# A change to a kernel

A Trainium2 kernel in raw Bass. Each change is traced through the code before it is run; then its result is given, and at the end why.

## The reference

~~~python
import numpy as np
import jax
import jax.numpy as jnp
def _softmax(x, axis=-1):
    return jax.nn.softmax(x, axis=axis)
def _gelu(x):
    return jax.nn.gelu(x, approximate=True)
def _silu(x):
    return jax.nn.silu(x)
def _sigmoid(x):
    return jax.nn.sigmoid(x)
def _layernorm(x, axis=-1, eps=1e-05):
    m = jnp.mean(x, axis=axis, keepdims=True)
    v = jnp.var(x, axis=axis, keepdims=True)
    return (x - m) / jnp.sqrt(v + eps)
def _scatter_add(tgt, idx, src, axis=0):
    return tgt.at[idx].add(src)
def _segment_sum(src, seg, n):
    return jax.ops.segment_sum(src, seg, n)
kernel_name = 'mk_adj_resnorm_d2_adj_r2_4facb4'
def setup_inputs(seed: int=0):
    np.random.seed(seed)
    _w = jnp.asarray
    def _rec_inputs():
        import jax
        import jax.numpy as jnp
        _gk = jax.random.key(seed)
        x = -0.0005207 + 1.001 * jax.random.normal(jax.random.fold_in(_gk, 1), (4096, 128), jnp.float32)
        _w = (1.0 + jnp.arange(4096, dtype=jnp.float32)) ** (-0.5)
        _w = _w / _w.mean()
        _pij = jnp.clip(0.000976562 * _w[:, None] * _w[None, :], 0.0, 1.0)
        _a = jax.random.uniform(jax.random.fold_in(_gk, 2), (4096, 4096)) < _pij
        adj = _a.astype(jnp.int32)
        return (x, adj)
    x, adj = _rec_inputs()
    def _L0_gnn_setup():
        import jax, jax.numpy as jnp
        import numpy as np
        N, D = (8192, 128)
        key = jax.random.key(seed)
        k1, k2 = jax.random.split(key)
        x = jax.random.normal(k1, (N, D), dtype=jnp.float32)
        adj = jax.random.randint(k2, (N, N), 0, 2, dtype=jnp.int32)
        return {'x': x, 'adj': adj}
    _L0_gnn_all = _L0_gnn_setup()
    _L0_gnn_in = {k: v for k, v in _L0_gnn_all.items() if k in ()}
    del _L0_gnn_all
    def _L1_gnn_setup():
        import jax, jax.numpy as jnp
        import numpy as np
        N = 4096
        D_IN = 128
        D_HID = 128
        D_OUT = 128
        key = jax.random.key(seed)
        k_x, k_a, k0, k1, k2, k3 = jax.random.split(key, 6)
        x = jax.random.normal(k_x, (N, D_IN), dtype=jnp.float32)
        adj_matrix = jax.random.randint(k_a, (N, N), 0, 2, dtype=jnp.int32)
        s0 = 1.0 / np.sqrt(D_IN)
        s1 = 1.0 / np.sqrt(D_HID)
        w_self_0 = jax.random.uniform(k0, (D_HID, D_IN), jnp.float32, -s0, s0)
        w_neigh_0 = jax.random.uniform(k1, (D_HID, D_IN), jnp.float32, -s0, s0)
        w_self_1 = jax.random.uniform(k2, (D_OUT, D_HID), jnp.float32, -s1, s1)
        w_neigh_1 = jax.random.uniform(k3, (D_OUT, D_HID), jnp.float32, -s1, s1)
        return {'x': x, 'adj_matrix': adj_matrix, 'w_self_0': w_self_0, 'w_neigh_0': w_neigh_0, 'w_self_1': w_self_1, 'w_neigh_1': w_neigh_1}
    _L1_gnn_all = _L1_gnn_setup()
    _L1_gnn_in = {k: v for k, v in _L1_gnn_all.items() if k in ('w_self_0', 'w_neigh_0', 'w_self_1', 'w_neigh_1')}
    del _L1_gnn_all
    return {'x': x, 'adj': adj, 'L1_gnn_w_self_0': _L1_gnn_in['w_self_0'], 'L1_gnn_w_neigh_0': _L1_gnn_in['w_neigh_0'], 'L1_gnn_w_self_1': _L1_gnn_in['w_self_1'], 'L1_gnn_w_neigh_1': _L1_gnn_in['w_neigh_1']}
def reference(x, adj, L1_gnn_w_self_0, L1_gnn_w_neigh_0, L1_gnn_w_self_1, L1_gnn_w_neigh_1):
    import jax
    import jax.numpy as jnp
    def _L0_gnn_ref(x, adj):
        import jax, jax.numpy as jnp
        import numpy as np
        N, D = (8192, 128)
        a = adj.astype(x.dtype)
        return x + jnp.matmul(a, x)
    def _L1_gnn_ref(x, adj_matrix, w_self_0, w_neigh_0, w_self_1, w_neigh_1):
        import jax, jax.numpy as jnp
        import numpy as np
        N = 4096
        D_IN = 128
        D_HID = 128
        D_OUT = 128
        A = adj_matrix.astype(x.dtype)
        def layer(h, w_self, w_neigh):
            neigh = A @ h
            return jax.nn.relu(h @ w_self.T + neigh @ w_neigh.T)
        h = layer(x, w_self_0, w_neigh_0)
        return layer(h, w_self_1, w_neigh_1)
    x = _layernorm(x + _L0_gnn_ref(x, adj), axis=-1)
    x = _layernorm(x + _L1_gnn_ref(x, adj, L1_gnn_w_self_0, L1_gnn_w_neigh_0, L1_gnn_w_self_1, L1_gnn_w_neigh_1), axis=-1)
    return x
_drawn_inputs = setup_inputs
def setup_inputs(seed=0):
    import zlib
    import numpy as np
    out = dict(_drawn_inputs(seed))
    spreads = {}
    factors = {}
    for name, (base, spread) in spreads.items():
        noise = np.random.default_rng([zlib.crc32(name.encode()), seed]).standard_normal(out[name].shape)
        drawn = base * np.exp(spread * noise) if base else spread * noise
        out[name] = jnp.asarray(drawn.astype(out[name].dtype))
    for name, factor in factors.items():
        out[name] = (out[name] * factor).astype(out[name].dtype)
    return out
~~~

## The kernel

This version passes the check below.

~~~python
from contextlib import ExitStack
import concourse.bass as bass
from concourse import mybir
F32 = mybir.dt.float32
F16 = mybir.dt.float16
BF16 = mybir.dt.bfloat16
F8 = mybir.dt.float8e4
I32 = mybir.dt.int32
U32 = mybir.dt.uint32
ALU = mybir.AluOpType
ACT = mybir.ActivationFunctionType
AX = mybir.AxisListType
P = 128
N = 4096
D = 128
TILES = N // P
GT = 4
GW = GT * P
GROUPS = N // GW
CHUNKS = TILES // GT
CW = GT * GW
NCHUNK = GROUPS * CHUNKS
SLOTS = 3
HELD = 4
EPS = 1e-5
SPLIT_EXP = 14
EXP_MASK = 0x7F800000
EXP_ONE = 1 << 23
def held_schedule():
    order = [(g, j) for last in range(GROUPS) for g in range(HELD) for j in range(GROUPS)
             if max(g, j) == last]
    order.sort(key=lambda b: (max(b), 0 if b[1] < max(b) else 1, b[0], b[1]))
    at, n = {}, 0
    for s in range(1, GROUPS):
        for c in range(1, CHUNKS, 2):
            if n < len(order):
                g, j = order[n]
                if g < s and (j < s - 1 or (j == s - 1 and c >= 5)):
                    at[(s, c)] = order[n]
                    n += 1
    return at, sorted(order[n:])
def graph_layers(nc, x, adj_t, wn0, wn0_t, ws0_t, w1_t, x1_dram, out):
    held_at, held_rest = held_schedule()
    held_first, held_last = {}, {}
    for b in [held_at[k] for k in sorted(held_at)] + held_rest:
        held_first.setdefault(b[0], b)
        held_last[b[0]] = b
    with ExitStack() as ctx:
        def sb(name, shape, dt):
            return ctx.enter_context(nc.sbuf_tensor(name, shape, dt))
        def sem(name):
            return ctx.enter_context(nc.semaphore(name))
        a8 = sb("a8", [P, GROUPS, TILES, GW], F8)
        stage = sb("stage", [P, SLOTS, CW], I32)
        xparts = sb("xparts", [P, TILES, 2 * D], F16)
        gparts = sb("gparts", [P, TILES, 2 * D], F16)
        rows = sb("rows", [P, TILES, D], F32)
        turned = sb("turned", [P, GW], F32)
        junk = sb("junk", [P, CW // 2], BF16)
        wn0t_sb = sb("wn0t_sb", [P, D], F32)
        ws0t_sb = sb("ws0t_sb", [P, D], F32)
        w1t_sb = sb("w1t_sb", [P, 2 * D], F32)
        ident = sb("ident", [P, P], F32)
        ones = sb("ones", [P, P], F32)
        peaks = sb("peaks", [P, 16], F32)
        bound = sb("bound", [P, 4], F32)
        brow = sb("brow", [P, 4], F32)
        clamped = sb("clamped", [P, 4], F32)
        expo = sb("expo", [P, 4], I32)
        scale = sb("scale", [P, 4], F32)
        inv = sb("inv", [P, 4], F32)
        two_sx = sb("two_sx", [P, 1], F32)
        eps_sx = sb("eps_sx", [P, 1], F32)
        eps_t = sb("eps_t", [P, 1], F32)
        stats = sb("stats", [P, GT, 6], F32)
        mv = sb("mv", [P, GT, 2], F32)
        std = sb("std", [P, GT], F32)
        rstd = sb("rstd", [P, GT], F32)
        widest = sb("widest", [P, NCHUNK], F32)
        ps = ctx.enter_context(nc.psum_tensor("ps", [P, 8, GW], F32))
        sums1 = ps[:, 0:2, :].rearrange("p b (t c) -> p (b t) c", t=2)
        MA, MB = 2, 3
        def acc_bank(g):
            return 4 + g if g < HELD else (0, 1, 4, 5)[g - HELD]
        P3_BANKS = (0, 1, 6, 7)
        g1 = xparts[:].bitcast(F32)
        x_in = [sem(f"x_in{q}") for q in range(4)]
        w_in = sem("w_in")
        adj_in = [sem(f"adj_in{k}") for k in range(SLOTS)]
        consts_ready = sem("consts_ready")
        bound_ready = sem("bound_ready")
        act_chain = sem("act_chain")
        dve_chain = sem("dve_chain")
        peaks_ready = sem("peaks_ready")
        peaks_turned = sem("peaks_turned")
        row_ready = sem("row_ready")
        spread = sem("spread")
        scale_ready = sem("scale_ready")
        x_hi = sem("x_hi")
        x_lo = sem("x_lo")
        cast_done = sem("cast_done")
        checked = sem("checked")
        pass1_done = sem("pass1_done")
        pass1_read = sem("pass1_read")
        var_ready = sem("var_ready")
        std_ready = sem("std_ready")
        x1_ready = sem("x1_ready")
        x1_turned = sem("x1_turned")
        x1t_ready = sem("x1t_ready")
        x1_stored = sem("x1_stored")
        g0_done = sem("g0_done")
        rt_done = sem("rt_done")
        rt_copied = sem("rt_copied")
        g0_hi = sem("g0_hi")
        g0_lo = sem("g0_lo")
        pass2_done = sem("pass2_done")
        h1_summed = sem("h1_summed")
        h1_ready = sem("h1_ready")
        g1u_done = sem("g1u_done")
        g1_copied = sem("g1_copied")
        u_copied = sem("u_copied")
        g1_peak = sem("g1_peak")
        g1_hi = sem("g1_hi")
        g1_lo = sem("g1_lo")
        x1_back = [sem(f"x1_back{h}") for h in range(2)]
        pass3_done = sem("pass3_done")
        pass3_read = sem("pass3_read")
        var3_ready = sem("var3_ready")
        std3_ready = sem("std3_ready")
        out_ready = sem("out_ready")
        out_stored = sem("out_stored")
        by_node = lambda t: t.rearrange("(n p) d -> p n d", p=P)
        x_nodes, x1_nodes, out_nodes = by_node(x), by_node(x1_dram), by_node(out)
        block = ctx.enter_context(nc.Block())
        @block.sync
        def _(sp):
            q = TILES // 4
            for k in range(4):
                sp.dma_start(rows[:, k * q:(k + 1) * q, :], x_nodes[:, k * q:(k + 1) * q, :]).then_inc(x_in[k], 16)
            sp.dma_start(turned[:, 0:D], wn0).then_inc(w_in, 16)
            sp.dma_start(wn0t_sb[:], wn0_t).then_inc(w_in, 16)
            sp.dma_start(ws0t_sb[:], ws0_t).then_inc(w_in, 16)
            sp.dma_start(w1t_sb[:], w1_t).then_inc(w_in, 16)
            for n in range(SLOTS):
                sp.dma_start(stage[:, n, :], adj_t[n]).then_inc(adj_in[n], 16)
            rounds = (NCHUNK - SLOTS) // SLOTS
            with sp.Fori(0, rounds) as r:
                for k in range(SLOTS):
                    sp.wait_ge(cast_done, r * SLOTS + (k + 1))
                    sp.wait_ge(checked, r * SLOTS + (k + 1))
                    sp.dma_start(stage[:, k, :], adj_t[bass.ds(r * SLOTS + (SLOTS + k), 1)].rearrange("o p c -> p (o c)")
                                 ).then_inc(adj_in[k], 16)
            for n in range(SLOTS + rounds * SLOTS, NCHUNK):
                sp.wait_ge(cast_done, n - SLOTS + 1)
                sp.wait_ge(checked, n - SLOTS + 1)
                sp.dma_start(stage[:, n % SLOTS, :], adj_t[n]).then_inc(adj_in[n % SLOTS], 16)
            half = TILES // 2
            for h in range(2):
                sp.wait_ge(g1_hi, GROUPS // 2 * (h + 1))
                sp.wait_ge(g1_lo, GROUPS // 2 * (h + 1))
                sp.wait_ge(x1_stored, 16 * GROUPS)
                sp.dma_start(g1[:, h * half:(h + 1) * half, :], x1_nodes[:, h * half:(h + 1) * half, :]
                             ).then_inc(x1_back[h], 16)
            stores = 0
            for t in range(TILES):
                if t % GT == GT - 1 and t < TILES - GT:
                    sp.wait_ge(out_ready, t + 1)
                    sp.dma_start(out_nodes[:, t + 1 - GT:t + 1, :], rows[:, t + 1 - GT:t + 1, :]).then_inc(out_stored, 16)
                    stores += 1
                elif t >= TILES - GT:
                    sp.wait_ge(out_ready, t + 1)
                    sp.dma_start(out_nodes[:, t:t + 1, :], rows[:, t:t + 1, :]).then_inc(out_stored, 16)
                    stores += 1
            sp.wait_ge(out_stored, 16 * stores)
        @block.gpsimd
        def _(pool):
            nc.gpsimd.memset(ident[:], 0.0).then_inc(consts_ready, 1)
            nc.gpsimd.memset(ones[:], 1.0).then_inc(consts_ready, 1)
            nc.gpsimd.memset(eps_t[:], EPS).then_inc(consts_ready, 1)
            pool.wait_ge(consts_ready, 3)
            nc.gpsimd.affine_select(out=ident[:], in_=ident[:], compare_op=ALU.not_equal, fill=1.0, base=0,
                                    pattern=[[-1, P]], channel_multiplier=1).then_inc(consts_ready, 1)
        @block.scalar
        def _(act):
            act.wait_ge(w_in, 16 * 4)
            nc.scalar.activation(turned[:, D:2 * D], turned[:, 0:D], ACT.Square, accum_out=peaks[:, 15:16]).then_inc(act_chain, 1)
            act.wait_ge(act_chain, 1)
            nc.scalar.activation(bound[:, 1:2], peaks[:, 15:16], ACT.Sqrt, scale=float(D)).then_inc(bound_ready, 1)
            def cast(n):
                act.wait_ge(adj_in[n % SLOTS], 16 * (n // SLOTS + 1))
                g, c = divmod(n, CHUNKS)
                nc.scalar.activation(a8[:, g, c * GT:(c + 1) * GT, :],
                                     stage[:, n % SLOTS, :].rearrange("p (t i) -> p t i", t=GT),
                                     ACT.Copy, saturate=False).then_inc(cast_done, 1)
            def group_std(s):
                act.wait_ge(var_ready, s + 1)
                nc.scalar.activation(std[:], mv[:, :, 1], ACT.Sqrt, bias=eps_sx[:]).then_inc(std_ready, 1)
            def copy_x1t(s):
                act.wait_ge(x1_turned, s + 1)
                nc.scalar.activation(turned[:], ps[:, MA, :], ACT.Copy).then_inc(x1t_ready, 1)
                act.wait_ge(x1_ready, s + 1)
                act.dma_start(x1_nodes[:, s * GT:(s + 1) * GT, :], rows[:, s * GT:(s + 1) * GT, :]).then_inc(x1_stored, 16)
            def split_g0(s):
                act.wait_ge(g0_done, s + 1)
                nc.scalar.activation(gparts[:, s * GT:(s + 1) * GT, 0:D], ps[:, MB, :].rearrange("p (t d) -> p t d", t=GT),
                                     ACT.Copy, scale=scale[:, 1:2]).then_inc(g0_hi, 1)
            def copy_rt(s):
                act.wait_ge(rt_done, s + 1)
                act.wait_ge(x1_stored, 16 * (s + 1))
                nc.scalar.activation(rows[:, s * GT:(s + 1) * GT, :].rearrange("p t d -> p (t d)"), ps[:, MA, :],
                                     ACT.Copy).then_inc(rt_copied, 1)
            def split_x(c):
                nc.scalar.activation(xparts[:, c * GT:(c + 1) * GT, 0:D], rows[:, c * GT:(c + 1) * GT, :],
                                     ACT.Copy, scale=scale[:, 0:1]).then_inc(x_hi, 1)
            for s in range(GROUPS):
                for c in range(CHUNKS):
                    cast(s * CHUNKS + c)
                    if s == 0:
                        if c == 0:
                            act.wait_ge(scale_ready, 1)
                        split_x(c)
                    elif c == 0:
                        group_std(s - 1)
                    elif c == 1:
                        copy_x1t(s - 1)
                    elif c == 3:
                        split_g0(s - 1)
                        copy_rt(s - 1)
            group_std(GROUPS - 1)
            copy_x1t(GROUPS - 1)
            split_g0(GROUPS - 1)
            copy_rt(GROUPS - 1)
            for g in range(GROUPS):
                act.wait_ge(h1_summed, g + 1)
                if g == 0:
                    act.wait_ge(rt_done, GROUPS)
                else:
                    act.wait_ge(g1u_done, g)
                nc.scalar.activation(turned[:], rows[:, g * GT:(g + 1) * GT, :].rearrange("p t d -> p (t d)"),
                                     ACT.Relu).then_inc(h1_ready, 1)
                act.wait_ge(g1u_done, g + 1)
                nc.scalar.activation(g1[:, g * GT:(g + 1) * GT, :], ps[:, MA, :].rearrange("p (t d) -> p t d", t=GT),
                                     ACT.Copy).then_inc(g1_copied, 1)
                act.wait_ge(h1_ready, g + 1)
                nc.scalar.activation(rows[:, g * GT:(g + 1) * GT, :], ps[:, MB, :].rearrange("p (t d) -> p t d", t=GT),
                                     ACT.Copy).then_inc(u_copied, 1)
            act.wait_ge(scale_ready, 2)
            act.wait_ge(pass2_done, GROUPS)
            act.wait_ge(g1_copied, GROUPS)
            for g in range(GROUPS):
                nc.scalar.activation(gparts[:, g * GT:(g + 1) * GT, 0:D], g1[:, g * GT:(g + 1) * GT, :],
                                     ACT.Copy, scale=scale[:, 2:3]).then_inc(g1_hi, 1)
            for t in range(TILES):
                act.wait_ge(var3_ready, t + 1)
                nc.scalar.activation(std[:, 0:1], mv[:, 0, 1:2], ACT.Sqrt, bias=eps_t[:]).then_inc(std3_ready, 1)
        @block.tensor
        def _(pe):
            def turn_peaks(cols, banks_free):
                for sem_, value in banks_free:
                    pe.wait_ge(sem_, value)
                for k, col in enumerate(cols):
                    mm = pe.matmul(ps[0:1, MA, k * P:(k + 1) * P], bound[:, col:col + 1], ident[:], start=True, stop=True)
                mm.then_inc(peaks_turned, 1)
            def spread_peaks(count, n):
                pe.wait_ge(row_ready, n)
                pe.matmul(ps[:, MB, 0:count], ones[0:1, :], brow[0:1, 0:count], start=True, stop=True).then_inc(spread, 1)
            def pass1_chunk(s, c):
                pe.wait_ge(cast_done, s * CHUNKS + c + 1)
                if s == 0:
                    pe.wait_ge(x_lo, c + 1)
                elif c == 0:
                    pe.wait_ge(pass1_read, s)
                for j in range(c * GT, (c + 1) * GT):
                    for t in range(GT):
                        mm = pe.matmul(sums1[:, t, :], a8[:, s, j, t * P:(t + 1) * P], xparts[:, j, :],
                                       start=(j == 0 and t % 2 == 0), stop=(j == TILES - 1), skip_group_check=True)
                if c == CHUNKS - 1:
                    mm.then_inc(pass1_done, 1)
            def turn_x1(s):
                pe.wait_ge(x1_ready, s + 1)
                if s >= 1:
                    pe.wait_ge(rt_copied, s)
                for t in range(GT):
                    mm = pe.transpose(ps[:, MA, t * P:(t + 1) * P], rows[:, s * GT + t, :], ident[:])
                mm.then_inc(x1_turned, 1)
            def small_products0(s):
                pe.wait_ge(x1t_ready, s + 1)
                if s >= 1:
                    pe.wait_ge(g0_lo, s)
                for t in range(GT):
                    mm = pe.matmul(ps[:, MB, t * P:(t + 1) * P], turned[:, t * P:(t + 1) * P], wn0t_sb[:],
                                   start=True, stop=True)
                mm.then_inc(g0_done, 1)
                pe.matmul(ps[:, MA, :], ws0t_sb[:], turned[:], start=True, stop=True).then_inc(rt_done, 1)
            def pass2_block(g, jg):
                pe.wait_ge(g0_lo, jg + 1)
                first = held_first[g] == (g, jg) if g < HELD else jg == 0
                last = held_last[g] == (g, jg) if g < HELD else jg == GROUPS - 1
                for j in range(jg * GT, (jg + 1) * GT):
                    for part in range(2):
                        mm = pe.matmul(ps[:, acc_bank(g), :], gparts[:, j, part * D:(part + 1) * D], a8[:, g, j, :],
                                       start=(first and j == jg * GT and part == 0),
                                       stop=(last and j == jg * GT + GT - 1 and part == 1))
                if last:
                    mm.then_inc(pass2_done, 1)
            def small_products1(g):
                pe.wait_ge(h1_ready, g + 1)
                if g == 0:
                    pe.wait_ge(rt_copied, GROUPS)
                else:
                    pe.wait_ge(u_copied, g)
                for part, bank in enumerate((MA, MB)):
                    for t in range(GT):
                        mm = pe.matmul(ps[:, bank, t * P:(t + 1) * P], turned[:, t * P:(t + 1) * P],
                                       w1t_sb[:, part * D:(part + 1) * D], start=True, stop=True)
                mm.then_inc(g1u_done, 1)
            pe.wait_ge(consts_ready, 4)
            pe.wait_ge(w_in, 16 * 4)
            turn_peaks((0, 1), [(peaks_ready, 1), (bound_ready, 1)])
            spread_peaks(2, 1)
            for s in range(GROUPS):
                for c in range(CHUNKS):
                    pass1_chunk(s, c)
                    if s and c == 0:
                        turn_x1(s - 1)
                    if s and c == 2:
                        small_products0(s - 1)
                    if (s, c) in held_at:
                        pass2_block(*held_at[(s, c)])
            first_rest = [b for b in held_rest if b[1] < GROUPS - 1]
            last_rest = [b for b in held_rest if b[1] == GROUPS - 1]
            half = len(first_rest) // 2
            for b in first_rest[:half]:
                pass2_block(*b)
            turn_x1(GROUPS - 1)
            for b in first_rest[half:]:
                pass2_block(*b)
            small_products0(GROUPS - 1)
            for g, jg in last_rest:
                pass2_block(g, jg)
                if g >= 1:
                    small_products1(g - 1)
            for g in range(HELD, GROUPS):
                if g >= HELD + 2:
                    pe.wait_ge(h1_summed, g - HELD - 2 + 1)
                else:
                    pe.wait_ge(pass1_read, GROUPS)
                for jg in range(GROUPS):
                    pass2_block(g, jg)
                small_products1(g - 1)
            small_products1(GROUPS - 1)
            turn_peaks((2,), [(peaks_ready, 2), (g1_copied, GROUPS)])
            pe.wait_ge(u_copied, GROUPS)
            spread_peaks(1, 2)
            for t in range(TILES):
                bank = P3_BANKS[t % 4]
                if t >= 4:
                    pe.wait_ge(pass3_read, t - 3)
                else:
                    pe.wait_ge(h1_summed, GROUPS)
                for j in range(TILES):
                    if t == 0 and j % GT == 0:
                        pe.wait_ge(g1_lo, j // GT + 1)
                    mm = pe.matmul(ps[:, bank, 0:2 * D], a8[:, t // GT, j, (t % GT) * P:(t % GT + 1) * P], gparts[:, j, :],
                                   start=(j == 0), stop=(j == TILES - 1))
                mm.then_inc(pass3_done, 1)
        @block.vector
        def _(dve):
            steps = [0]
            def link(ins):
                steps[0] += 1
                ins.then_inc(dve_chain, 1)
                dve.wait_ge(dve_chain, steps[0])
            def make_scales(first, count, n):
                dve.wait_ge(peaks_turned, n)
                nc.vector.tensor_reduce(brow[0:1, 0:count], ps[0:1, MA, 0:count * P].rearrange("p (k i) -> p k i", k=count),
                                        AX.X, ALU.max).then_inc(row_ready, 1)
                dve.wait_ge(spread, n)
                cols = slice(first, first + count)
                link(nc.vector.tensor_scalar(clamped[:, cols], ps[:, MB, 0:count], 2.0 ** -36, 2.0 ** 100, ALU.max, ALU.min))
                link(nc.vector.tensor_scalar(expo[:, cols], clamped[:, cols].bitcast(I32), EXP_MASK, None, ALU.bitwise_and))
                link(nc.vector.tensor_scalar(inv[:, cols].bitcast(I32), expo[:, cols], float(SPLIT_EXP * EXP_ONE), None,
                                             ALU.subtract))
                link(nc.vector.tensor_scalar(scale[:, cols].bitcast(I32), expo[:, cols], -1.0,
                                             float((2 * 127 + SPLIT_EXP) * EXP_ONE), ALU.mult, ALU.add))
            def check_range(n):
                dve.wait_ge(adj_in[n % SLOTS], 16 * (n // SLOTS + 1))
                if n:
                    dve.wait_ge(checked, n)
                v = stage[:, n % SLOTS, :].bitcast(U32)
                nc.vector.tensor_tensor_reduce(junk[:], v[:, 0:CW // 2], v[:, CW // 2:CW], 1.0, 0.0, ALU.add, ALU.max,
                                               widest[:, n:n + 1]).then_inc(checked, 1)
            def norm_stats(s):
                r = rows[:, s * GT:(s + 1) * GT, :]
                dve.wait_ge(pass1_done, s + 1)
                link(nc.vector.scalar_tensor_tensor(r, r, two_sx[:], sums1[:, :, 0:D], ALU.mult, ALU.add))
                nc.vector.tensor_tensor(r, r, sums1[:, :, D:2 * D], ALU.add).then_inc(pass1_read, 1)
                dve.wait_ge(pass1_read, s + 1)
                for t in range(GT):
                    ins = nc.vector.bn_stats(stats[:, t, :], rows[:, s * GT + t, :])
                link(ins)
                for t in range(GT):
                    ins = nc.vector.bn_aggr(mv[:, t, :], stats[:, t, :])
                ins.then_inc(var_ready, 1)
            def normalize(s):
                dve.wait_ge(std_ready, s + 1)
                link(nc.vector.reciprocal(rstd[:], std[:]))
                for t in range(GT):
                    r = rows[:, s * GT + t, :]
                    ins = nc.vector.tensor_scalar(r, r, mv[:, t, 0:1], rstd[:, t:t + 1], ALU.subtract, ALU.mult)
                ins.then_inc(x1_ready, 1)
            def split_g0_lo(s):
                dve.wait_ge(g0_hi, s + 1)
                tiles = slice(s * GT, (s + 1) * GT)
                nc.vector.scalar_tensor_tensor(gparts[:, tiles, D:2 * D], ps[:, MB, :].rearrange("p (t d) -> p t d", t=GT),
                                               scale[:, 1:2], gparts[:, tiles, 0:D], ALU.mult, ALU.subtract
                                               ).then_inc(g0_lo, 1)
            for q in range(4):
                dve.wait_ge(x_in[q], 16)
                ins = nc.vector.tensor_reduce(peaks[:, q:q + 1], rows[:, 8 * q:8 * (q + 1), :], AX.XY, ALU.max,
                                              apply_absolute_value=True)
            link(ins)
            nc.vector.tensor_reduce(bound[:, 0:1], peaks[:, 0:4], AX.X, ALU.max).then_inc(peaks_ready, 1)
            make_scales(0, 2, 1)
            nc.vector.tensor_scalar(two_sx[:], scale[:, 0:1], 2.0, None, ALU.mult)
            nc.vector.tensor_scalar(eps_sx[:], scale[:, 0:1], scale[:, 0:1], EPS, ALU.mult, ALU.mult
                                    ).then_inc(scale_ready, 1)
            for s in range(GROUPS):
                for c in range(CHUNKS):
                    if s == 0:
                        dve.wait_ge(x_hi, c + 1)
                        tiles = slice(c * GT, (c + 1) * GT)
                        nc.vector.scalar_tensor_tensor(xparts[:, tiles, D:2 * D], rows[:, tiles, :], scale[:, 0:1],
                                                       xparts[:, tiles, 0:D], ALU.mult, ALU.subtract).then_inc(x_lo, 1)
                    elif c == 0:
                        norm_stats(s - 1)
                    elif c == 1:
                        normalize(s - 1)
                    elif c == 4:
                        split_g0_lo(s - 1)
                    check_range(s * CHUNKS + c)
            norm_stats(GROUPS - 1)
            normalize(GROUPS - 1)
            split_g0_lo(GROUPS - 1)
            for g in range(GROUPS):
                dve.wait_ge(pass2_done, g + 1)
                dve.wait_ge(rt_copied, g + 1)
                r = rows[:, g * GT:(g + 1) * GT, :].rearrange("p t d -> p (t d)")
                nc.vector.scalar_tensor_tensor(r, ps[:, acc_bank(g), :], inv[:, 1:2], r, ALU.mult, ALU.add
                                               ).then_inc(h1_summed, 1)
                dve.wait_ge(g1_copied, g + 1)
                nc.vector.tensor_reduce(peaks[:, g:g + 1], g1[:, g * GT:(g + 1) * GT, :], AX.XY, ALU.max,
                                        apply_absolute_value=True).then_inc(g1_peak, 1)
            dve.wait_ge(g1_peak, GROUPS)
            nc.vector.tensor_reduce(bound[:, 2:3], peaks[:, 0:GROUPS], AX.X, ALU.max).then_inc(peaks_ready, 1)
            make_scales(2, 1, 2)
            nc.vector.memset(peaks[:, 15:16], 0.0).then_inc(scale_ready, 1)
            for g in range(GROUPS):
                dve.wait_ge(g1_hi, g + 1)
                tiles = slice(g * GT, (g + 1) * GT)
                nc.vector.scalar_tensor_tensor(gparts[:, tiles, D:2 * D], g1[:, tiles, :], scale[:, 2:3],
                                               gparts[:, tiles, 0:D], ALU.mult, ALU.subtract).then_inc(g1_lo, 1)
            for t in range(TILES):
                r = rows[:, t, :]
                bank = P3_BANKS[t % 4]
                dve.wait_ge(pass3_done, t + 1)
                dve.wait_ge(u_copied, t // GT + 1)
                link(nc.vector.scalar_tensor_tensor(r, ps[:, bank, 0:D], inv[:, 2:3], r, ALU.mult, ALU.add))
                nc.vector.scalar_tensor_tensor(r, ps[:, bank, D:2 * D], inv[:, 2:3], r, ALU.mult, ALU.add
                                               ).then_inc(pass3_read, 1)
                dve.wait_ge(pass3_read, t + 1)
                dve.wait_ge(x1_back[t // (TILES // 2)], 16)
                link(nc.vector.scalar_tensor_tensor(r, r, 0.0, g1[:, t, :], ALU.max, ALU.add))
                link(nc.vector.bn_stats(stats[:, 0, :], r))
                nc.vector.bn_aggr(mv[:, 0, :], stats[:, 0, :]).then_inc(var3_ready, 1)
                dve.wait_ge(std3_ready, t + 1)
                link(nc.vector.reciprocal(rstd[:, 0:1], std[:, 0:1]))
                nc.vector.tensor_scalar(r, r, mv[:, 0, 0:1], rstd[:, 0:1], ALU.subtract, ALU.mult).then_inc(out_ready, 1)
def kernel(x, adj, L1_gnn_w_self_0, L1_gnn_w_neigh_0, L1_gnn_w_self_1, L1_gnn_w_neigh_1):
    import numpy as np
    import concourse.bacc as bacc
    from concourse.bass_utils import run_bass_kernel_spmd
    adj_t = np.ascontiguousarray(
        np.asarray(adj).reshape(GROUPS, GW, CHUNKS, GT, P).transpose(0, 2, 4, 3, 1)).reshape(NCHUNK, P, CW)
    wn1_t, ws1_t = np.asarray(L1_gnn_w_neigh_1).T, np.asarray(L1_gnn_w_self_1).T
    arrays = {
        "in_x": np.ascontiguousarray(x),
        "in_adj_t": adj_t,
        "in_wn0": np.ascontiguousarray(L1_gnn_w_neigh_0),
        "in_wn0_t": np.ascontiguousarray(np.asarray(L1_gnn_w_neigh_0).T),
        "in_ws0_t": np.ascontiguousarray(np.asarray(L1_gnn_w_self_0).T),
        "in_w1_t": np.ascontiguousarray(np.concatenate([wn1_t, ws1_t], axis=1)),
    }
    nc = bacc.Bacc("TRN2", target_bir_lowering=False, num_devices=1)
    aps = [nc.dram_tensor(k, a.shape, mybir.dt.from_np(a.dtype), kind="ExternalInput").ap() for k, a in arrays.items()]
    x1_dram = nc.dram_tensor("x1_dram", (N, D), F32, kind="Internal").ap()
    out = nc.dram_tensor("out_0", (N, D), F32, kind="ExternalOutput").ap()
    graph_layers(nc, *aps, x1_dram, out)
    r = run_bass_kernel_spmd(nc, [arrays], core_ids=[0])
    return r.results[0]["out_0"]
~~~

## The check

Each version is built for the chip and then run in the instruction-level simulator with its race detector on. The run must end, and the outputs must be finite and agree with the reference within bounds. A version can fail by a data race, a semaphore race, a deadlock, NaN or inf, wrong values, a read of memory that it has not written, or a refusal by the build. The simulator fills memory that was never written with NaN and refuses most reads of bytes that still belong to an earlier tile.

## Change 1, to the kernel above

~~~diff
--- before.py
+++ after.py
@@ -21,8 +21,10 @@
 CW = GT * GW
 NCHUNK = GROUPS * CHUNKS
 SLOTS = 3
-HELD = 4
+HELD = 5
+ACT_TILES = 3
 EPS = 1e-5
+C_STATS, C_STD, C_NORM, C_TURN, C_COPY, C_SMALL, C_SPLIT, C_SELF, C_COPY_RT = 0, 1, 1, 1, 2, 3, 4, 5, 6
 SPLIT_EXP = 14
 EXP_MASK = 0x7F800000
 EXP_ONE = 1 << 23
@@ -32,10 +34,10 @@
     order.sort(key=lambda b: (max(b), 0 if b[1] < max(b) else 1, b[0], b[1]))
     at, n = {}, 0
     for s in range(1, GROUPS):
-        for c in range(1, CHUNKS, 2):
+        for c in range(CHUNKS):
             if n < len(order):
                 g, j = order[n]
-                if g < s and (j < s - 1 or (j == s - 1 and c >= 5)):
+                if g < s and (j < s - 1 or (j == s - 1 and c > C_SPLIT)):
                     at[(s, c)] = order[n]
                     n += 1
     return at, sorted(order[n:])
@@ -69,20 +71,24 @@
         expo = sb("expo", [P, 4], I32)
         scale = sb("scale", [P, 4], F32)
         inv = sb("inv", [P, 4], F32)
-        two_sx = sb("two_sx", [P, 1], F32)
-        eps_sx = sb("eps_sx", [P, 1], F32)
-        eps_t = sb("eps_t", [P, 1], F32)
+        cols = sb("cols", [P, 4], F32)
+        two_sx = cols[:, 0:1]
+        eps_sx = cols[:, 1:2]
+        eps4_sx = cols[:, 2:3]
+        eps4 = cols[:, 3:4]
         stats = sb("stats", [P, GT, 6], F32)
         mv = sb("mv", [P, GT, 2], F32)
+        std2 = sb("std2", [P, GT], F32)
+        quot = sb("quot", [P, GT], F32)
         std = sb("std", [P, GT], F32)
         rstd = sb("rstd", [P, GT], F32)
         widest = sb("widest", [P, NCHUNK], F32)
         ps = ctx.enter_context(nc.psum_tensor("ps", [P, 8, GW], F32))
         sums1 = ps[:, 0:2, :].rearrange("p b (t c) -> p (b t) c", t=2)
-        MA, MB = 2, 3
+        MA, MB = 2, 1
         def acc_bank(g):
-            return 4 + g if g < HELD else (0, 1, 4, 5)[g - HELD]
-        P3_BANKS = (0, 1, 6, 7)
+            return 3 + g if g < HELD else (0, 3, 4)[g - HELD]
+        P3_BANKS = (5, 6, 7, 0)
         g1 = xparts[:].bitcast(F32)
         x_in = [sem(f"x_in{q}") for q in range(4)]
         w_in = sem("w_in")
@@ -98,7 +104,8 @@
         scale_ready = sem("scale_ready")
         x_hi = sem("x_hi")
         x_lo = sem("x_lo")
-        cast_done = sem("cast_done")
+        cast_act = sem("cast_act")
+        cast_dve = sem("cast_dve")
         checked = sem("checked")
         pass1_done = sem("pass1_done")
         pass1_read = sem("pass1_read")
@@ -146,12 +153,14 @@
             rounds = (NCHUNK - SLOTS) // SLOTS
             with sp.Fori(0, rounds) as r:
                 for k in range(SLOTS):
-                    sp.wait_ge(cast_done, r * SLOTS + (k + 1))
+                    sp.wait_ge(cast_act, r * SLOTS + (k + 1))
+                    sp.wait_ge(cast_dve, r * SLOTS + (k + 1))
                     sp.wait_ge(checked, r * SLOTS + (k + 1))
                     sp.dma_start(stage[:, k, :], adj_t[bass.ds(r * SLOTS + (SLOTS + k), 1)].rearrange("o p c -> p (o c)")
                                  ).then_inc(adj_in[k], 16)
             for n in range(SLOTS + rounds * SLOTS, NCHUNK):
-                sp.wait_ge(cast_done, n - SLOTS + 1)
+                sp.wait_ge(cast_act, n - SLOTS + 1)
+                sp.wait_ge(cast_dve, n - SLOTS + 1)
                 sp.wait_ge(checked, n - SLOTS + 1)
                 sp.dma_start(stage[:, n % SLOTS, :], adj_t[n]).then_inc(adj_in[n % SLOTS], 16)
             half = TILES // 2
@@ -176,7 +185,7 @@
         def _(pool):
             nc.gpsimd.memset(ident[:], 0.0).then_inc(consts_ready, 1)
             nc.gpsimd.memset(ones[:], 1.0).then_inc(consts_ready, 1)
-            nc.gpsimd.memset(eps_t[:], EPS).then_inc(consts_ready, 1)
+            nc.gpsimd.memset(eps4, 4 * EPS).then_inc(consts_ready, 1)
             pool.wait_ge(consts_ready, 3)
             nc.gpsimd.affine_select(out=ident[:], in_=ident[:], compare_op=ALU.not_equal, fill=1.0, base=0,
                                     pattern=[[-1, P]], channel_multiplier=1).then_inc(consts_ready, 1)
@@ -189,12 +198,12 @@
             def cast(n):
                 act.wait_ge(adj_in[n % SLOTS], 16 * (n // SLOTS + 1))
                 g, c = divmod(n, CHUNKS)
-                nc.scalar.activation(a8[:, g, c * GT:(c + 1) * GT, :],
-                                     stage[:, n % SLOTS, :].rearrange("p (t i) -> p t i", t=GT),
-                                     ACT.Copy, saturate=False).then_inc(cast_done, 1)
+                nc.scalar.activation(a8[:, g, c * GT:c * GT + ACT_TILES, :],
+                                     stage[:, n % SLOTS, 0:ACT_TILES * GW].rearrange("p (t i) -> p t i", t=ACT_TILES),
+                                     ACT.Copy, saturate=False).then_inc(cast_act, 1)
             def group_std(s):
                 act.wait_ge(var_ready, s + 1)
-                nc.scalar.activation(std[:], mv[:, :, 1], ACT.Sqrt, bias=eps_sx[:]).then_inc(std_ready, 1)
+                nc.scalar.activation(std2[:], mv[:, :, 1], ACT.Sqrt, bias=eps4_sx, scale=4.0).then_inc(std_ready, 1)
             def copy_x1t(s):
                 act.wait_ge(x1_turned, s + 1)
                 nc.scalar.activation(turned[:], ps[:, MA, :], ACT.Copy).then_inc(x1t_ready, 1)
@@ -202,7 +211,7 @@
                 act.dma_start(x1_nodes[:, s * GT:(s + 1) * GT, :], rows[:, s * GT:(s + 1) * GT, :]).then_inc(x1_stored, 16)
             def split_g0(s):
                 act.wait_ge(g0_done, s + 1)
-                nc.scalar.activation(gparts[:, s * GT:(s + 1) * GT, 0:D], ps[:, MB, :].rearrange("p (t d) -> p t d", t=GT),
+                nc.scalar.activation(gparts[:, s * GT:(s + 1) * GT, 0:D], ps[:, MA, :].rearrange("p (t d) -> p t d", t=GT),
                                      ACT.Copy, scale=scale[:, 1:2]).then_inc(g0_hi, 1)
             def copy_rt(s):
                 act.wait_ge(rt_done, s + 1)
@@ -212,20 +221,25 @@
             def split_x(c):
                 nc.scalar.activation(xparts[:, c * GT:(c + 1) * GT, 0:D], rows[:, c * GT:(c + 1) * GT, :],
                                      ACT.Copy, scale=scale[:, 0:1]).then_inc(x_hi, 1)
+            for n in range(SLOTS):
+                cast(n)
+            act.wait_ge(scale_ready, 1)
             for s in range(GROUPS):
                 for c in range(CHUNKS):
-                    cast(s * CHUNKS + c)
                     if s == 0:
-                        if c == 0:
-                            act.wait_ge(scale_ready, 1)
                         split_x(c)
-                    elif c == 0:
-                        group_std(s - 1)
-                    elif c == 1:
-                        copy_x1t(s - 1)
-                    elif c == 3:
-                        split_g0(s - 1)
-                        copy_rt(s - 1)
+                    n = s * CHUNKS + c
+                    if n >= SLOTS:
+                        cast(n)
+                    if s:
+                        if c == C_STD:
+                            group_std(s - 1)
+                        if c == C_COPY:
+                            copy_x1t(s - 1)
+                        if c == C_SPLIT:
+                            split_g0(s - 1)
+                        if c == C_COPY_RT:
+                            copy_rt(s - 1)
             group_std(GROUPS - 1)
             copy_x1t(GROUPS - 1)
             split_g0(GROUPS - 1)
@@ -252,7 +266,7 @@
                                      ACT.Copy, scale=scale[:, 2:3]).then_inc(g1_hi, 1)
             for t in range(TILES):
                 act.wait_ge(var3_ready, t + 1)
-                nc.scalar.activation(std[:, 0:1], mv[:, 0, 1:2], ACT.Sqrt, bias=eps_t[:]).then_inc(std3_ready, 1)
+                nc.scalar.activation(std2[:, 0:1], mv[:, 0, 1:2], ACT.Sqrt, bias=eps4, scale=4.0).then_inc(std3_ready, 1)
         @block.tensor
         def _(pe):
             def turn_peaks(cols, banks_free):
@@ -265,7 +279,8 @@
                 pe.wait_ge(row_ready, n)
                 pe.matmul(ps[:, MB, 0:count], ones[0:1, :], brow[0:1, 0:count], start=True, stop=True).then_inc(spread, 1)
             def pass1_chunk(s, c):
-                pe.wait_ge(cast_done, s * CHUNKS + c + 1)
+                pe.wait_ge(cast_act, s * CHUNKS + c + 1)
+                pe.wait_ge(cast_dve, s * CHUNKS + c + 1)
                 if s == 0:
                     pe.wait_ge(x_lo, c + 1)
                 elif c == 0:
@@ -283,14 +298,14 @@
                 for t in range(GT):
                     mm = pe.transpose(ps[:, MA, t * P:(t + 1) * P], rows[:, s * GT + t, :], ident[:])
                 mm.then_inc(x1_turned, 1)
-            def small_products0(s):
+            def neighbour_product0(s):
                 pe.wait_ge(x1t_ready, s + 1)
-                if s >= 1:
-                    pe.wait_ge(g0_lo, s)
                 for t in range(GT):
-                    mm = pe.matmul(ps[:, MB, t * P:(t + 1) * P], turned[:, t * P:(t + 1) * P], wn0t_sb[:],
+                    mm = pe.matmul(ps[:, MA, t * P:(t + 1) * P], turned[:, t * P:(t + 1) * P], wn0t_sb[:],
                                    start=True, stop=True)
                 mm.then_inc(g0_done, 1)
+            def self_product0(s):
+                pe.wait_ge(g0_lo, s + 1)
                 pe.matmul(ps[:, MA, :], ws0t_sb[:], turned[:], start=True, stop=True).then_inc(rt_done, 1)
             def pass2_block(g, jg):
                 pe.wait_ge(g0_lo, jg + 1)
@@ -321,33 +336,37 @@
             for s in range(GROUPS):
                 for c in range(CHUNKS):
                     pass1_chunk(s, c)
-                    if s and c == 0:
+                    if s and c == C_TURN:
                         turn_x1(s - 1)
-                    if s and c == 2:
-                        small_products0(s - 1)
+                    if s and c == C_SMALL:
+                        neighbour_product0(s - 1)
+                    if s and c == C_SELF:
+                        self_product0(s - 1)
                     if (s, c) in held_at:
                         pass2_block(*held_at[(s, c)])
-            first_rest = [b for b in held_rest if b[1] < GROUPS - 1]
-            last_rest = [b for b in held_rest if b[1] == GROUPS - 1]
-            half = len(first_rest) // 2
-            for b in first_rest[:half]:
+            ready = [b for b in held_rest if b[1] < GROUPS - 1]
+            third = -(-len(ready) // 3)
+            for b in ready[:third]:
                 pass2_block(*b)
             turn_x1(GROUPS - 1)
-            for b in first_rest[half:]:
+            for b in ready[third:2 * third]:
                 pass2_block(*b)
-            small_products0(GROUPS - 1)
-            for g, jg in last_rest:
-                pass2_block(g, jg)
+            neighbour_product0(GROUPS - 1)
+            for b in ready[2 * third:]:
+                pass2_block(*b)
+            self_product0(GROUPS - 1)
+            for g in range(GROUPS):
+                if g < HELD:
+                    pass2_block(g, GROUPS - 1)
+                else:
+                    if g == HELD:
+                        pe.wait_ge(pass1_read, GROUPS)
+                    else:
+                        pe.wait_ge(h1_summed, g - HELD)
+                    for jg in range(GROUPS):
+                        pass2_block(g, jg)
                 if g >= 1:
                     small_products1(g - 1)
-            for g in range(HELD, GROUPS):
-                if g >= HELD + 2:
-                    pe.wait_ge(h1_summed, g - HELD - 2 + 1)
-                else:
-                    pe.wait_ge(pass1_read, GROUPS)
-                for jg in range(GROUPS):
-                    pass2_block(g, jg)
-                small_products1(g - 1)
             small_products1(GROUPS - 1)
             turn_peaks((2,), [(peaks_ready, 2), (g1_copied, GROUPS)])
             pe.wait_ge(u_copied, GROUPS)
@@ -390,10 +409,15 @@
                 v = stage[:, n % SLOTS, :].bitcast(U32)
                 nc.vector.tensor_tensor_reduce(junk[:], v[:, 0:CW // 2], v[:, CW // 2:CW], 1.0, 0.0, ALU.add, ALU.max,
                                                widest[:, n:n + 1]).then_inc(checked, 1)
+            def cast(n):
+                g, c = divmod(n, CHUNKS)
+                dve.wait_ge(adj_in[n % SLOTS], 16 * (n // SLOTS + 1))
+                nc.vector.tensor_copy(a8[:, g, c * GT + ACT_TILES, :], stage[:, n % SLOTS, ACT_TILES * GW:CW],
+                                      saturate=False).then_inc(cast_dve, 1)
             def norm_stats(s):
                 r = rows[:, s * GT:(s + 1) * GT, :]
                 dve.wait_ge(pass1_done, s + 1)
-                link(nc.vector.scalar_tensor_tensor(r, r, two_sx[:], sums1[:, :, 0:D], ALU.mult, ALU.add))
+                link(nc.vector.scalar_tensor_tensor(r, r, two_sx, sums1[:, :, 0:D], ALU.mult, ALU.add))
                 nc.vector.tensor_tensor(r, r, sums1[:, :, D:2 * D], ALU.add).then_inc(pass1_read, 1)
                 dve.wait_ge(pass1_read, s + 1)
                 for t in range(GT):
@@ -402,9 +426,15 @@
                 for t in range(GT):
                     ins = nc.vector.bn_aggr(mv[:, t, :], stats[:, t, :])
                 ins.then_inc(var_ready, 1)
+            def root_step(n, eps):
+                cols = slice(0, n)
+                link(nc.vector.reciprocal(rstd[:, cols], std2[:, cols]))
+                link(nc.vector.scalar_tensor_tensor(quot[:, cols], mv[:, cols, 1], eps, rstd[:, cols], ALU.add, ALU.mult))
+                link(nc.vector.scalar_tensor_tensor(std[:, cols], std2[:, cols], 0.25, quot[:, cols], ALU.mult, ALU.add))
+                link(nc.vector.reciprocal(rstd[:, cols], std[:, cols]))
             def normalize(s):
                 dve.wait_ge(std_ready, s + 1)
-                link(nc.vector.reciprocal(rstd[:], std[:]))
+                root_step(GT, eps_sx)
                 for t in range(GT):
                     r = rows[:, s * GT + t, :]
                     ins = nc.vector.tensor_scalar(r, r, mv[:, t, 0:1], rstd[:, t:t + 1], ALU.subtract, ALU.mult)
@@ -412,7 +442,7 @@
             def split_g0_lo(s):
                 dve.wait_ge(g0_hi, s + 1)
                 tiles = slice(s * GT, (s + 1) * GT)
-                nc.vector.scalar_tensor_tensor(gparts[:, tiles, D:2 * D], ps[:, MB, :].rearrange("p (t d) -> p t d", t=GT),
+                nc.vector.scalar_tensor_tensor(gparts[:, tiles, D:2 * D], ps[:, MA, :].rearrange("p (t d) -> p t d", t=GT),
                                                scale[:, 1:2], gparts[:, tiles, 0:D], ALU.mult, ALU.subtract
                                                ).then_inc(g0_lo, 1)
             for q in range(4):
@@ -422,9 +452,13 @@
             link(ins)
             nc.vector.tensor_reduce(bound[:, 0:1], peaks[:, 0:4], AX.X, ALU.max).then_inc(peaks_ready, 1)
             make_scales(0, 2, 1)
-            nc.vector.tensor_scalar(two_sx[:], scale[:, 0:1], 2.0, None, ALU.mult)
-            nc.vector.tensor_scalar(eps_sx[:], scale[:, 0:1], scale[:, 0:1], EPS, ALU.mult, ALU.mult
+            nc.vector.tensor_scalar(two_sx, scale[:, 0:1], 2.0, None, ALU.mult)
+            nc.vector.tensor_scalar(eps_sx, scale[:, 0:1], scale[:, 0:1], EPS, ALU.mult, ALU.mult)
+            nc.vector.tensor_scalar(eps4_sx, scale[:, 0:1], scale[:, 0:1], 4 * EPS, ALU.mult, ALU.mult
                                     ).then_inc(scale_ready, 1)
+            for n in range(SLOTS):
+                cast(n)
+                check_range(n)
             for s in range(GROUPS):
                 for c in range(CHUNKS):
                     if s == 0:
@@ -432,13 +466,16 @@
                         tiles = slice(c * GT, (c + 1) * GT)
                         nc.vector.scalar_tensor_tensor(xparts[:, tiles, D:2 * D], rows[:, tiles, :], scale[:, 0:1],
                                                        xparts[:, tiles, 0:D], ALU.mult, ALU.subtract).then_inc(x_lo, 1)
-                    elif c == 0:
+                    n = s * CHUNKS + c
+                    if s and c == C_STATS:
                         norm_stats(s - 1)
-                    elif c == 1:
+                    if n >= SLOTS:
+                        cast(n)
+                        check_range(n)
+                    if s and c == C_NORM:
                         normalize(s - 1)
-                    elif c == 4:
+                    if s and c == C_SPLIT:
                         split_g0_lo(s - 1)
-                    check_range(s * CHUNKS + c)
             norm_stats(GROUPS - 1)
             normalize(GROUPS - 1)
             split_g0_lo(GROUPS - 1)
@@ -474,7 +511,7 @@
                 link(nc.vector.bn_stats(stats[:, 0, :], r))
                 nc.vector.bn_aggr(mv[:, 0, :], stats[:, 0, :]).then_inc(var3_ready, 1)
                 dve.wait_ge(std3_ready, t + 1)
-                link(nc.vector.reciprocal(rstd[:, 0:1], std[:, 0:1]))
+                root_step(1, EPS)
                 nc.vector.tensor_scalar(r, r, mv[:, 0, 0:1], rstd[:, 0:1], ALU.subtract, ALU.mult).then_inc(out_ready, 1)
 def kernel(x, adj, L1_gnn_w_self_0, L1_gnn_w_neigh_0, L1_gnn_w_self_1, L1_gnn_w_neigh_1):
     import numpy as np
~~~

### Trace

1. The hunks in order.
- Constants: `HELD = 5`, `ACT_TILES = 3`, and the `C_*` placements.
- `held_schedule`: every chunk is a slot, and the newest j is allowed only at `c > C_SPLIT`.
- SBUF: `cols` replaces three columns; `std2` and `quot` are new.
- PSUM: `MB` 3→1, `acc_bank` 3..7 then 0,3,4, and `P3_BANKS` (5,6,7,0).
- `cast_done` becomes `cast_act` and `cast_dve`, with waits on SP and PE.
- Pool memset goes to `eps4`.
- ACT: three-tile casts, `std2`, `split_g0` from MA, reordered loop.
- PE: `small_products0` is split in two, and the tail loops are rewritten.
- DVE: one-tile `cast`, `root_step`, `eps4_sx`, reordered loop.

2. Space. `a8` 131072, `stage` 24576, `xparts`, `gparts` and `rows` 49152: 204800. `turned` and `junk` add 4096, the weights 2048, `ident` and `ones` 1024: 211968. `peaks` is 64, and six columns padded to 32 bytes are 192. `cols` 32, `stats` 96, `mv`, `std2`, `quot`, `std`, `rstd` 160, `widest` 256. The total is 212768. The Trainium skill's SBUF page gives about 208 KiB usable, which is 212992. It fits, but tightly; under the same padding the old total was equal.

3. Does bank 1 as MB collide with `sums1` (banks 0 and 1)? First use: `spread_peaks(2, 1)` writes it, and DVE reads it into `clamped`. Pass 1 chunk 0 waits `x_lo` 1, which DVE issues after that linked read. Next use: `small_products1(0)` follows `pass2_block(0, 7)`, which waits `g0_lo` 8. DVE raises that after `norm_stats(7)`, whose `pass1_read` it waited for. Last use: `spread_peaks(1, 2)` waits `u_copied` 8. Bank 1 is never shared in time.

4. Bank 2 (MA) now has four tenants per group. `turn_x1(s)` waits `rt_copied` s. ACT copies it, giving `x1t_ready` s+1, and `neighbour_product0` waits that. ACT reads it in `split_g0`, then DVE reads after `g0_hi` s+1, so the two readers do not overlap; the PSUM page counts read against read as a collision too. `self_product0` waits `g0_lo` s+1, and `copy_rt` waits `rt_done`. `turned` is rewritten by `copy_x1t(s+1)`, after `x1_turned` from transposes behind the self product; the TensorE page says matmuls complete in program order. Each handover has a wait.

5. Accumulators. g 0..4 use banks 3..7. g=5 uses bank 0 after `pass1_read` 8. g=6 uses bank 3 after `h1_summed` 1 (g0's reader). g=7 uses bank 4 after `h1_summed` 2 (g1's reader). Pass 3 starts with `h1_summed` 8, so banks 5,6,7,0 are read out.

6. The schedule by hand. s=1: (0,0) at c=5. s=2: (1,0) at 0, (0,1) at 5, (1,1) at 6. s=3: (2,0),(2,1) at 0,1, then (0,2),(1,2),(2,2) at 5..7. s=4: (3,0..2) at 0..2, then (0..2,3). s=5: (3,3), (4,0..3), then (0..2,4). s=6: (3,4),(4,4), then (0..2,5). s=7: (3,5),(4,5), then (0..2,6). Left over: (3,6),(4,6) and five with jg=7. `ready` has two entries and `third` is 1, so slices give one, one, none. The final loop runs (g,7) for g<5. 40 blocks are each run once, `held_first` is (g,0) and `held_last` is (g,7): start and stop flags match.

7. Can the loop deadlock at s≥1? At c0 DVE runs `norm_stats`, and PE chunk (s,0) waits `pass1_read` s. At c1 ACT waits `var_ready` from DVE c0; DVE casts and checks, then waits `std_ready`; PE waits `x1_ready` after chunk 1. At c2 ACT copies x1. At c3 PE makes g0. At c4 ACT casts then splits, and DVE casts, checks, then splits. At c5 PE waits `g0_lo`, already past both engines' c4 casts. At c6 ACT waits `rt_done` from PE c5, whose chunk needs only casts issued earlier. Stage slot n needs only casts and checks of n-3, which precede any such wait. A held block with j=s-1 sits at c≥5, after `g0_lo` s. No cycle appears.

8. Start and tail. ACT casts 0..2 before `scale_ready`, from slots loaded unconditionally; DVE does its own after the scales; ACT then runs `split_x(0)`. Chunk 3 needs counts of 1 on `cast_act`, `cast_dve` and `checked`, all available. In the tail `h1_summed` 2 needs `g1_copied` 1, from `small_products1(0)`, issued at g=1 before g=7's wait. That closes.

9. Are all `a8` bytes written before PE reads? ACT covers tiles c*4..c*4+2 from stage words 0..1535; DVE covers c*4+3 from 1536..2047. Shapes are [P,3,512] and [P,512]. PE waits both semaphores. SP waits both and `checked` before reloading, so no `adj_in` increment overtakes a waiter. Integers 0 and 1 are exact in fp8. Whether `tensor_copy` takes `saturate=False` is not printed; activation does take it in the passing code.

10. New operands. `eps_sx` is written by DVE without its own increment and read by DVE in `root_step`. It precedes the `scale_ready` increment in the strict FIFO; ACT waits that before `x_hi`, and DVE waits `x_hi` before group 0 ends. `eps4_sx` reaches ACT through `scale_ready`. `eps4` from Pool is ordered through PE's `consts_ready` 4 and everything after. The local `cols` names in `turn_peaks`, `make_scales` and `root_step` do not touch the tensor, whose views are already made.

11. Arithmetic of `root_step`. `std2` = sqrt(4v+4e) = 2σ. `quot` = (v+e)/(2σ) = σ/2. `std` = 0.25·2σ + σ/2 = σ, and then the reciprocal. This is one Newton step, and pass 1 uses e·sx² consistently. Every step is linked, so the stale same-engine read of the VectorE page is avoided. `std2` is overwritten only after `var_ready` s+1 or `var3_ready` t+1, which DVE issues after its reads of it. `mv[:, 0:4, 1]` and `std2` are both [P,4].

12. Weighing. No fault was found in banks, semaphores, order or values. The riskiest new access is bank 1 shared by `sums1` and MB, closed by `pe.wait_ge(g0_lo, jg + 1)` before `small_products1(0)`. The remaining doubt is the `saturate` keyword on `tensor_copy` and the tight SBUF. The forecast is a pass.

Verdict before the run: it passes the check (chance of passing: 88 in 100).

### Result

The version passed the check.

## Why change 1 passed

A near version produced NaN or inf:

~~~text
NonfiniteError: gparts has 30665 nonfinite elements, 46.79107666015625%
~~~

From that version to this one:

~~~diff
--- before.py
+++ after.py
@@ -212,5 +212,5 @@
             def split_g0(s):
                 act.wait_ge(g0_done, s + 1)
-                nc.scalar.activation(gparts[:, s * GT:(s + 1) * GT, 0:D], ps[:, MB, :].rearrange("p (t d) -> p t d", t=GT),
+                nc.scalar.activation(gparts[:, s * GT:(s + 1) * GT, 0:D], ps[:, MA, :].rearrange("p (t d) -> p t d", t=GT),
                                      ACT.Copy, scale=scale[:, 1:2]).then_inc(g0_hi, 1)
             def copy_rt(s):
@@ -443,5 +443,5 @@
                 dve.wait_ge(g0_hi, s + 1)
                 tiles = slice(s * GT, (s + 1) * GT)
-                nc.vector.scalar_tensor_tensor(gparts[:, tiles, D:2 * D], ps[:, MB, :].rearrange("p (t d) -> p t d", t=GT),
+                nc.vector.scalar_tensor_tensor(gparts[:, tiles, D:2 * D], ps[:, MA, :].rearrange("p (t d) -> p t d", t=GT),
                                                scale[:, 1:2], gparts[:, tiles, 0:D], ALU.mult, ALU.subtract
                                                ).then_inc(g0_lo, 1)
~~~

`MB` is now bank 1, which is also half of `sums1 = ps[:, 0:2, :]`. While group s runs pass 1, bank 1 holds live partial sums, so the small layer-0 products must stay out of it. `neighbour_product0` writes `ps[:, MA, ...]`, and both readers, `split_g0` and `split_g0_lo`, read `ps[:, MA, :]`. The order on bank 2 is kept by `g0_done`, then `g0_hi`, then `g0_lo`, and `self_product0` overwrites it only after `pe.wait_ge(g0_lo, s + 1)`.

The near version differs only in those two reads, which still name `MB`. `g0_done` then announces a product in bank 2 that nobody reads, and ACT converts the partial sums of the next group. One `split_g0` writes 128 × 4 × 128 = 65536 elements, and 30665 of them is the printed 46.79%. Likely these sums, already carrying `scale[:, 0:1]`, were multiplied again by `scale[:, 1:2]` and passed the fp16 range. Half of bank 1's columns are sums of the small low parts, which would fit a share just under one half. The message names `gparts`, not the instruction. In the kernel before the change `MB` was bank 3, outside `sums1`, and `small_products0` wrote it.

The deciding rule, that reader and writer name one bank and that bank 1 is live in pass 1, comes from the code.

On a chip. No chip run of this version is shown, and a pass in the simulator leaves that open.

The trace in hindsight. The forecast was right. Step 4 decided it: it lists the tenants of bank 2 in order, with `split_g0` and then the DVE read both on MA, and a wait at each handover. Step 3 shows that the uses left on bank 1 fall before and after pass 1. The recount gives 212768 bytes, 40 blocks, two in `ready`, and banks 0, 3 and 4 for g = 5 to 7. Step 4 miscounts in one place: bank 2 has three tenants per group, not four, namely the transposes of `turn_x1`, the `neighbour_product0` result and the `self_product0` result. Its handovers are right. Step 9 left `saturate=False` on `tensor_copy` open, and step 12 called the SBUF tight; the pass shows that the build takes both. Step 2's padding to 32 bytes and its limit are confirmed only as far as that the kernel fits.

To carry over. When a change moves a scratch PSUM name onto a bank that an accumulator uses, list each write and read under both the old and the new name, and check that each reader names the bank its semaphore's producer wrote.
